# A change to a kernel

A Trainium2 kernel in Tile for eight cores. Each change is traced through the code before it is run; then its result is given, and at the end why.

## The inputs

From the reference program:

~~~python
kernel_name = 'mk_metaformer_d2_conv_nhwc256_r4_7118b2'
~~~

The reference program's inputs, by name, type and shape, before any split over the cores:

~~~text
x: bfloat16 [8, 56, 56, 64]
L0_conv_qkv_w: bfloat16 [192, 64]
L0_conv_qkv_b: bfloat16 [192]
L0_conv_lepe_w: bfloat16 [64, 1, 3, 3]
L0_conv_lepe_b: bfloat16 [64]
L0_conv_out_w: bfloat16 [64, 64]
L0_conv_out_b: bfloat16 [64]
L0_ffn_router_w: bfloat16 [8, 64]
L0_ffn_w1: bfloat16 [8, 64, 64]
L0_ffn_b1: bfloat16 [8, 64]
L0_ffn_w2: bfloat16 [8, 64, 64]
L0_ffn_b2: bfloat16 [8, 64]
L1_conv_kernel: bfloat16 [3, 3, 64, 64]
L1_ffn_gate_w: bfloat16 [64, 8]
L1_ffn_gate_b: bfloat16 [8]
L1_ffn_W1: bfloat16 [8, 64, 128]
L1_ffn_b1: bfloat16 [8, 128]
L1_ffn_W2: bfloat16 [8, 128, 64]
L1_ffn_b2: bfloat16 [8, 64]
~~~

## The kernel

This version passes the check below.

~~~python
import numpy as np
from contextlib import ExitStack
from concourse import mybir
import concourse.bass as bass
F32 = mybir.dt.float32
BF = mybir.dt.bfloat16
F16 = mybir.dt.float16
U32 = mybir.dt.uint32
ALU = mybir.AluOpType
AF = mybir.ActivationFunctionType
AX = mybir.AxisListType
P, T, C = 112, 28, 64
NR = 49
HP = 58
GT = 448
def input_shard_spec():
    return {"x": (("core_a", "core_b", "hbm"), None, None, None)}
def _consts():
    ident = np.eye(128, dtype=np.float16)
    hm = np.zeros((64, 4), np.float32)
    ee = np.zeros((64, 4, 128), np.float32)
    for h in range(8):
        hm[h * 8:(h + 1) * 8, h % 4] = 1.0
        ee[h * 8:(h + 1) * 8, h // 2, (h % 2) * 64:(h % 2) * 64 + 64] = 1.0
    cen = (np.eye(64) - np.ones((64, 64)) / 64).astype(np.float16)
    return ident, hm, ee, cen
def kernel(tc, ins, outs):
    nc = tc.nc
    out = outs[0]
    V, S, G, PE, SP = nc.vector, nc.scalar, nc.gpsimd, nc.tensor, nc.sync
    ident_n, hm_n, ee_n, cen_n = _consts()
    c_ident = nc.inline_tensor(ident_n, name="c_ident")
    c_hm = nc.inline_tensor(hm_n, name="c_hm")
    c_ee = nc.inline_tensor(ee_n, name="c_ee")
    c_cen = nc.inline_tensor(cen_n, name="c_cen")
    NOSYNC = mybir.DependencyInfo(mybir.DependencyClass.NoSync, mybir.DependencyReason.DATA)
    def after(a, b):
        tc.add_manual_dep(a.ins, b.ins.name, NOSYNC, reason="order")
    with ExitStack() as st:
        cp = st.enter_context(tc.sbuf_pool(name="cp", bufs=1))
        def load(shape, dt, src, name, eng=SP):
            t = cp.tile(shape, dt, name=name)
            eng.dma_start(out=t[:], in_=src)
            return t
        x = cp.tile([P, T, C], BF, name="x_bf")
        xsrc = ins["x"][:, :, :, :].flatten().rearrange("(t p c) -> p t c", p=P, t=T)
        for g in range(4):
            (SP, S)[g % 2].dma_start(out=x[:, g * 7:g * 7 + 7, :], in_=xsrc[:, g * 7:g * 7 + 7, :])
        ident = load([128, 128], F16, c_ident[:, :], "ident")
        wqkv = load([64, 3, 64], BF, ins["L0_conv_qkv_w"][:, :].rearrange("(w o) c -> o w c", o=64), "wqkv")
        wqT_b = cp.tile([65, 3, 64], BF, name="wqT_b")
        SP.dma_start(out=wqT_b[64:65, :, :], in_=ins["L0_conv_qkv_b"][:].rearrange("(o w c) -> o w c", o=1, w=3))
        hm = load([64, 4], F32, c_hm[:, :], "hm")
        ee32 = load([64, 4, 128], F32, c_ee[:, :, :], "ee32")
        cen = load([64, 64], F16, c_cen[:, :], "cen")
        wo = load([64, 64], BF, ins["L0_conv_out_w"][:, :], "wo")
        lw = load([64, 9], BF, ins["L0_conv_lepe_w"][:, :, :, :].rearrange("c a h w -> c (a h w)"), "lw")
        lb = load([64, 1], BF, ins["L0_conv_lepe_b"][:].rearrange("(c o) -> c o", o=1), "lb")
        ob = load([64, 1], BF, ins["L0_conv_out_b"][:].rearrange("(c o) -> c o", o=1), "ob")
        rw = load([8, 64], BF, ins["L0_ffn_router_w"][:, :], "rw")
        w1a = cp.tile([65, 8, 64], BF, name="w1a")
        SP.dma_start(out=w1a[0:64], in_=ins["L0_ffn_w1"][:, :, :].rearrange("e i o -> i e o"))
        SP.dma_start(out=w1a[64:65], in_=ins["L0_ffn_b1"][:, :].rearrange("(a e) o -> a e o", a=1))
        w2a = load([128, 4, 64], BF, ins["L0_ffn_w2"][:, :, :].rearrange("(p two) h d -> (two h) p d", two=2), "w2a")
        b2a = load([8, 64], BF, ins["L0_ffn_b2"][:, :], "b2a")
        kw = load([64, 9, 64], BF, ins["L1_conv_kernel"][:, :, :, :].rearrange("a b i o -> i (a b) o"), "kw")
        gw = cp.tile([65, 8], BF, name="gw")
        SP.dma_start(out=gw[0:64], in_=ins["L1_ffn_gate_w"][:, :])
        SP.dma_start(out=gw[64:65], in_=ins["L1_ffn_gate_b"][:].rearrange("(o e) -> o e", o=1))
        w1b = cp.tile([65, 8, 128], BF, name="w1b")
        SP.dma_start(out=w1b[0:64], in_=ins["L1_ffn_W1"][:, :, :].rearrange("e i o -> i e o"))
        SP.dma_start(out=w1b[64:65], in_=ins["L1_ffn_b1"][:, :].rearrange("(a e) o -> a e o", a=1))
        w2b = load([128, 8, 64], BF, ins["L1_ffn_W2"][:, :, :].rearrange("e h d -> h e d"), "w2b")
        b2b = load([8, 64], BF, ins["L1_ffn_b2"][:, :], "b2b")
        def h16(src, shape, name, eng=G):
            t = cp.tile(shape, F16, name=name)
            eng.tensor_copy(t[:], src[:])
            return t
        wqkv_h = h16(wqkv, [64, 3, 64], "wqkv_h", V)
        wo_h = h16(wo, [64, 64], "wo_h")
        wo_p = cp.tile([64, 2, 4, 8], F16, name="wo_p")
        G.tensor_copy(wo_p[:], wo[:].rearrange("o (p two d) -> o two p d", two=2, d=8))
        rw_h = h16(rw, [8, 64], "rw_h")
        w1a_h = h16(w1a, [65, 8, 64], "w1a_h")
        w2a_h = h16(w2a, [128, 4, 64], "w2a_h")
        b2a_h = h16(b2a, [8, 64], "b2a_h")
        gw_h = h16(gw, [65, 8], "gw_h")
        w1b_h = h16(w1b, [65, 8, 128], "w1b_h")
        w2b_h = h16(w2b, [128, 8, 64], "w2b_h")
        b2b_h = h16(b2b, [8, 64], "b2b_h")
        lw_f = cp.tile([64, 9], F32, name="lw_f")
        G.tensor_copy(lw_f[:], lw[:])
        lb_h = h16(lb, [64, 1], "lb_h")
        identb = cp.tile([128, 128], BF, name="identb")
        G.tensor_copy(identb[:], ident[:])
        kb = cp.tile([64, 9, 64], F16, name="kb")
        G.tensor_scalar(kb[:], kw[:], 0.0, 2.0, ALU.is_ge, ALU.mult)
        G.tensor_scalar(kb[:], kb[:], -1.0, None, ALU.add)
        mhalf = cp.tile([128, T], F32, name="mhalf")
        G.memset(mhalf[:], -0.5)
        wqT = cp.tile([65, 3, 64], F16, name="wqT")
        wqTf = cp.tile([65, 2, 64], F32, name="wqTf")
        woT = cp.tile([64, 64], F16, name="woT")
        woTp = cp.tile([32, 2, 64], F16, name="woTp")
        rwT = cp.tile([64, 8], F16, name="rwT")
        at = cp.tile([64, 9, 64], F16, name="at")
        bcol = cp.tile([64, 1], F32, name="bcol")
        bdiag = cp.tile([128, 4, 128], BF, name="bdiag")
        nb3 = cp.tile([128, 4], F32, name="nb3")
        vT = cp.tile([64, HP * HP], F16, name="vT")
        V.memset(vT[:], 0.0)
        vTs = vT[:].rearrange("c (h w) -> c h w", w=HP)
        zT = cp.tile([64, HP * HP], F16, name="zT")
        G.memset(zT[:], 0.0)
        zTs = zT[:].rearrange("c (h w) -> c h w", w=HP)
        kT = cp.tile([64, NR * 64], F16, name="kT")
        qm = cp.tile([64, NR, 4, 64], F16, name="qm")
        va = cp.tile([64, NR, 4, 17], F16, name="va")
        G.memset(va[:, :, :, 16:17], 1.0)
        idx = cp.tile([NR, 8], U32, name="idx")
        def rstd_(var, eps, pool, n):
            rs = pool.tile([P, n], F32, name="rs")
            G.tensor_scalar(rs[:], var, 1.0 / C, eps, ALU.mult, ALU.add)
            G.tensor_tensor(out=rs[:], in0=rs[:], in1=mhalf[0:P, 0:n], op=ALU.pow)
            return rs
        with tc.psum_pool(name="ps1", bufs=2) as ps, tc.sbuf_pool(name="lnp", bufs=1) as lnp:
            for w in range(3):
                pt = ps.tile([64, 64], F16, name="ptw")
                PE.transpose(pt[:], wqkv_h[:, w, :], ident[0:64, 0:64])
                V.tensor_copy(wqT[0:64, w, :], pt[:])
            V.tensor_copy(wqT[64:65], wqT_b[64:65])
            V.tensor_copy(wqTf[:], wqT[:, 0:2, :])
            pt = ps.tile([64, 64], F16, name="ptw")
            PE.transpose(pt[:], wo_h[:], ident[0:64, 0:64])
            S.copy(woT[:], pt[:])
            for par in range(2):
                pt = ps.tile([32, 64], F16, name="ptw")
                PE.transpose(pt[:], wo_p[:, par].rearrange("o p d -> o (p d)"), ident[0:64, 0:64])
                S.copy(woTp[:, par, :], pt[:])
            pt = ps.tile([64, 8], F16, name="ptw")
            PE.transpose(pt[:], rw_h[:], ident[0:8, 0:8])
            S.copy(rwT[:], pt[:])
            xn = lnp.tile([P, T, C], F16, name="xn")
            xR = lnp.tile([65, NR, 64], F16, name="xR")
            G.memset(xR[64:65], 1.0)
            qT = lnp.tile([64, NR * 64], F16, name="qT")
            for g in range(4):
                sl = slice(g * 7, g * 7 + 7)
                sm = lnp.tile([P, 7], F32, name="sm", bufs=2)
                xc = lnp.tile([P, 7, C], F32, name="xc", bufs=2)
                sq = lnp.tile([P, 7, C], F32, name="sq", bufs=2)
                vr = lnp.tile([P, 7], F32, name="vr", bufs=2)
                V.tensor_reduce(sm[:], x[:, sl, :], AX.X, ALU.add)
                V.tensor_scalar(sm[:], sm[:], 1.0 / C, None, ALU.mult)
                V.tensor_tensor(out=xc[:], in0=x[:, sl, :], in1=sm[:].unsqueeze(2).broadcast_to([P, 7, C]), op=ALU.subtract)
                S.activation(sq[:], xc[:], AF.Square)
                V.tensor_reduce(vr[:], sq[:], AX.X, ALU.add)
                rs = rstd_(vr[:], 1e-6, lnp, 7)
                V.tensor_tensor(out=xn[:, sl, :], in0=xc[:], in1=rs[:].unsqueeze(2).broadcast_to([P, 7, C]), op=ALU.mult)
            xr = lnp.tile([65, NR], F32, name="xr")
            G.memset(xr[64:65, :], 64.0)
            qa = lnp.tile([64, 7, 2], F32, name="qa")
            for hr in range(7):
                pt = ps.tile([64, 4, P], F16, name="ptp")
                for j in range(4):
                    PE.transpose(pt[:, j, :], xn[:, hr * 4 + j, :], ident[0:P, 0:P])
                S.copy(xR[0:64, hr * 7:hr * 7 + 7, :].rearrange("c wr (hp wp) -> c hp wr wp", wp=8),
                       pt[:].rearrange("c t p -> c (t p)").rearrange("c (hp wr wp) -> c hp wr wp", hp=8, wp=8))
                reg = xR[:, hr * 7:hr * 7 + 7, :]
                V.tensor_reduce(xr[0:64, hr * 7:hr * 7 + 7], reg[0:64], AX.X, ALU.add)
                for which, dst in ((0, qT), (1, kT)):
                    pq = ps.tile([64, GT], F32, name="pq")
                    PE.matmul(pq[:], wqT[:, which, :], reg)
                    S.copy(dst[:, hr * GT:(hr + 1) * GT], pq[:])
                    V.tensor_reduce(qa[:, hr, which:which + 1], dst[:, hr * GT:(hr + 1) * GT], AX.X, ALU.max,
                                    apply_absolute_value=True)
                for h in range(4):
                    V.tensor_scalar(qm[:, hr * 7:hr * 7 + 7, h, :], qT[:, hr * GT:(hr + 1) * GT].rearrange("c (r q) -> c r q", q=64),
                                    hm[:, h:h + 1], 0.125, ALU.mult, ALU.mult)
                pv = ps.tile([64, 7, 64], F32, name="pq")
                for wr in range(7):
                    PE.matmul(pv[:, wr, :], reg[:, wr], wqT[:, 2, :])
                S.copy(va[:, hr * 7:hr * 7 + 7, :, 0:16], pv[:].rearrange("q r (p c) -> q r p c", c=16))
            qr = lnp.tile([64, 2, NR], F32, name="qr")
            for w in range(2):
                pr = ps.tile([64, NR], F32, name="pq")
                PE.matmul(pr[:], wqTf[:, w, :], xr[:])
                V.tensor_scalar(qr[:, w, :], pr[:], 1.0 / 64, None, ALU.mult)
            pa = ps.tile([NR, NR], F32, name="pq")
            PE.matmul(pa[:], qr[:, 0, :], qr[:, 1, :])
            ar = lnp.tile([NR, NR], F32, name="ar")
            V.tensor_copy(ar[:], pa[:])
            am = lnp.tile([NR, 8], F32, name="am")
            V.max(am[:], ar[:])
            V.max_index(idx[:], am[:], ar[:])
            qx = lnp.tile([64, 2], F32, name="qx")
            V.tensor_reduce(qx[:], qa[:].rearrange("c g k -> c k g"), AX.X, ALU.max)
            qp = lnp.tile([64, 1], F32, name="qp")
            V.tensor_tensor(out=qp[:], in0=qx[:, 0:1], in1=qx[:, 1:2], op=ALU.mult)
            V.tensor_scalar(qp[:], qp[:], 0.255, 1e-6, ALU.mult, ALU.add)
            pB = ps.tile([128, 4], F32, name="pq")
            for p in range(4):
                PE.matmul(pB[:, p:p + 1], ee32[:, p, :], qp[:])
            bb = lnp.tile([128, 4], BF, name="bb")
            V.tensor_copy(bb[:], pB[:])
            V.tensor_scalar(nb3[:], bb[:], -3.0000015, None, ALU.mult)
            bbf = lnp.tile([128, 4], F32, name="bbf")
            V.tensor_copy(bbf[:], bb[:])
            for p in range(4):
                V.tensor_scalar(bdiag[:, p, :], identb[:], bbf[:, p:p + 1], None, ALU.mult)
            for hr in range(7):
                pq = ps.tile([64, GT], F32, name="pq")
                PE.matmul(pq[:], wqT[:, 2, :], xR[:, hr * 7:hr * 7 + 7, :].rearrange("c wr (hp wp) -> c hp wr wp", wp=8))
                S.copy(vTs[:, 1 + 8 * hr:9 + 8 * hr, 1:57], pq[:].rearrange("c (h w) -> c h w", w=56))
            for k in range(9):
                G.tensor_scalar(at[:, k, :], woT[:], lw_f[:, k:k + 1], None, ALU.mult)
            pb = ps.tile([64, 1], F32, name="pq")
            PE.matmul(pb[:], woT[:], lb_h[:])
            V.tensor_tensor(out=bcol[:], in0=pb[:], in1=ob[:], op=ALU.add)
        xo = cp.tile([P, 7, 4, C], BF, name="xo")
        yTa, yTb = [], []
        for i in range(3):
            ta = cp.tile([65, GT], F16, name="yTa%d" % i)
            G.memset(ta[64:65], 1.0)
            yTa.append(ta)
            tb = cp.tile([65, GT], F16, name="yTb%d" % i)
            G.memset(tb[64:65], 1.0)
            yTb.append(tb)
        pss = st.enter_context(tc.psum_pool(name="pss", bufs=1))
        aw = st.enter_context(tc.sbuf_pool(name="aw", bufs=2))
        pw = st.enter_context(tc.sbuf_pool(name="pw", bufs=2))
        dr = st.enter_context(tc.tile_pool(name="dr", bufs=2, space=bass.MemoryType.DRAM))
        NU = 98
        kgs, vgs, U, pog, aTg, x1g, x2g, x3g, cwA, cwB = ({} for _ in range(10))
        def gather(r):
            kg = aw.tile([64, 4, 64], F16, name="kg", bufs=5)
            vg = aw.tile([128, 2, 4, 17], F16, name="vg", bufs=8)
            for i in range(4):
                rv = SP.value_load(idx[r:r + 1, i:i + 1], min_val=0, max_val=NR - 1)
                SP.dma_start(out=kg[:, i, :], in_=kT[:, bass.ds(rv * 64, 64)])
                SP.dma_start(out=vg[(i % 2) * 64:(i % 2) * 64 + 64, i // 2, :, :], in_=va[:, bass.ds(rv, 1), :, :])
            kgs[r], vgs[r] = kg, vg
        def scores(u):
            r, b = divmod(u, 2)
            d = {"sp": pss.tile([128, 2, 256], F32, name="sp", bufs=4)}
            for j in range(2):
                PE.matmul(d["sp"][:, j, :], qm[b * 32:b * 32 + 32, r, 2 * j:2 * j + 2, :], kgs[r][b * 32:b * 32 + 32],
                          start=(j == 0), stop=True, skip_group_check=True)
            d["mk"] = aw.tile([128, 2, 32], F32, name="mk", bufs=5)
            d["nm"] = aw.tile([128, 2], F32, name="nm", bufs=5)
            d["nm2"] = aw.tile([128, 2], F32, name="nm2", bufs=5)
            d["et"] = aw.tile([128, 2], F32, name="et", bufs=4)
            d["e"] = aw.tile([128, 2, 256], F32, name="e", bufs=6)
            U[u] = d
        def mx(u, it):
            for j in range(2):
                V.max(U[u]["mk"][:, j, it * 8:it * 8 + 8], U[u]["sp"][:, j, :])
        def sgn(u, it):
            d = U[u]
            sg = aw.tile([128, 2, 256], BF, name="sg", bufs=6)
            for j in range(2):
                S.activation(sg[:, j, :], d["sp"][:, j, :], AF.Sign, bias=d["mk"][:, j, it * 8 + 7:it * 8 + 8], scale=-1.0)
            for j in range(2):
                PE.matmul(d["sp"][:, j, :], bdiag[:, 2 * (u % 2) + j, :], sg[:, j, :], start=False, stop=True, skip_group_check=True)
        def first(u):
            d = U[u]
            mx(u, 0)
            V.tensor_scalar(d["nm"][:], d["mk"][:, :, 0], -1.0, None, ALU.mult)
            G.tensor_tensor(out=d["nm2"][:], in0=d["nm"][:], in1=nb3[:, 2 * (u % 2):2 * (u % 2) + 2], op=ALU.add)
            for j in range(2):
                S.activation(d["e"][:, j, :], d["sp"][:, j, :], AF.Exp, bias=d["nm"][:, j:j + 1])
            sgn(u, 0)
        def last(u):
            d = U[u]
            mx(u, 3)
            V.tensor_tensor(out=d["et"][:], in0=d["mk"][:, :, 31], in1=d["nm2"][:], op=ALU.add)
        def eexp(u):
            S.activation(U[u]["et"][:], U[u]["et"][:], AF.Exp)
        def mask(u, j):
            d = U[u]
            if j == 0:
                d["mm"] = aw.tile([128, 2, 256], F16, name="mm")
                d["pp"] = aw.tile([128, 2, 256], F16, name="pp", bufs=3)
            G.tensor_scalar(d["mm"][:, j, :], d["e"][:, j, :], d["et"][:, j:j + 1], None, ALU.is_ge)
            G.tensor_tensor(out=d["pp"][:, j, :], in0=d["mm"][:, j, :], in1=d["e"][:, j, :], op=ALU.mult)
        def ptr(u):
            d = U[u]
            pT = pss.tile([128, 2, 2, 128], F16, name="pT")
            for j in range(2):
                for hf in range(2):
                    PE.transpose(pT[:, hf, j, :], d["pp"][:, j, hf * 128:hf * 128 + 128], ident[:])
            d["pT"] = pT
        def pcopy(u):
            d = U[u]
            d["pTs"] = aw.tile([128, 2, 2, 128], F16, name="pTs")
            V.tensor_copy(d["pTs"][:], d["pT"][:])
        def pvm(u):
            r, b = divmod(u, 2)
            g, k = divmod(r, 7)
            if u % 14 == 0:
                pog[g] = pw.tile([128, 7, 4, 17], F32, name="po")
            d = U[u]
            d["pv"] = pss.tile([128, 2, 17], F32, name="pT")
            for j in range(2):
                for hf in range(2):
                    PE.matmul(d["pv"][:, j, :], d["pTs"][:, hf, j, :], vgs[r][:, hf, 2 * b + j, :],
                              start=(hf == 0), stop=(hf == 1))
        def pvc(u):
            r, b = divmod(u, 2)
            g, k = divmod(r, 7)
            V.tensor_copy(pog[g][:, k, 2 * b:2 * b + 2, :], U[u]["pv"][:])
            U.pop(u)
        def norm(g):
            po = pog[g]
            rec = pw.tile([128, 7, 4, 1], F32, name="rec", bufs=1)
            V.reciprocal(rec[:], po[:, :, :, 16:17])
            o = pw.tile([128, 7, 4, 8], F16, name="o")
            for par in range(2):
                sl = slice(par * 64, par * 64 + 64)
                V.tensor_tensor(out=o[sl], in0=po[sl, :, :, par * 8:par * 8 + 8],
                                in1=rec[sl].broadcast_to([64, 7, 4, 8]), op=ALU.mult)
            oT = pss.tile([32, 7, 2, 64], F16, name="pst", bufs=2)
            for k in range(7):
                PE.transpose(oT[:, k].rearrange("c a q -> c (a q)"), o[:, k].rearrange("q p d -> q (p d)"), ident[:])
            yield 2
            aT = pw.tile([32, 7, 2, 64], F16, name="aT")
            S.copy(aT[:], oT[:])
            aTg[g] = aT
        def ln_tok(xT_, eps, src):
            pc = pss.tile([P, 4, C], F32, name="pst", bufs=2)
            for j in range(4):
                PE.matmul(pc[:, j, :], xT_[:, j * P:(j + 1) * P], cen[:])
            yield 2
            cc_ = pw.tile([P, 4, C], F32, name="cc_")
            V.tensor_copy(cc_[:], pc[:])
            sq = pw.tile([P, 4, C], F32, name="sq")
            S.activation(sq[:], cc_[:], AF.Square)
            yield 2
            vr = pw.tile([P, 4], F32, name="vr")
            V.tensor_reduce(vr[:], sq[:], AX.X, ALU.add)
            rs = rstd_(vr[:], eps, pw, 4)
            yield 3
            V.tensor_tensor(out=src[:], in0=cc_[:], in1=rs[:].unsqueeze(2).broadcast_to([P, 4, C]), op=ALU.mult)
        def transp4(src, dst, n=C):
            pt = pss.tile([n, 4, P], F16, name="pst", bufs=2)
            for j in range(4):
                PE.transpose(pt[:, j, :], src[:, j, :], ident[0:P, 0:P])
            yield 2
            S.copy(dst, pt[:].rearrange("c t p -> c (t p)"))
        def router(yT_, kk, rhs, renorm, res):
            pl = pss.tile([P, 4, 8], F32, name="pst", bufs=2)
            for j in range(4):
                PE.matmul(pl[:, j, :], yT_[0:kk, j * P:(j + 1) * P], rhs)
            sh = [P, 4, 8]
            def tl(name, shape=sh, dt=F32):
                return pw.tile(shape, dt, name=name)
            lg, e1, e2, l2, ex = tl("lg"), tl("e1"), tl("e2"), tl("l2"), tl("ex")
            m1, z, p1, p2, d2 = (tl(n, [P, 4]) for n in ("m1", "z", "p1", "p2", "d2"))
            cw = tl("cw", sh, F16)
            def bc(a):
                return a[:].unsqueeze(2).broadcast_to(sh)
            yield 2
            V.tensor_copy(lg[:], pl[:])
            V.tensor_reduce(m1[:], lg[:], AX.X, ALU.max)
            V.tensor_tensor(out=ex[:], in0=lg[:], in1=bc(m1), op=ALU.subtract)
            V.tensor_scalar(e1[:], ex[:], 0.0, None, ALU.is_ge)
            S.activation(ex[:], ex[:], AF.Exp)
            yield 2
            V.scalar_tensor_tensor(out=l2[:], in0=e1[:], scalar=-2.0, in1=ex[:], op0=ALU.mult, op1=ALU.add)
            V.tensor_reduce(z[:], ex[:], AX.X, ALU.add)
            V.tensor_reduce(d2[:], l2[:], AX.X, ALU.max)
            V.reciprocal(p1[:], z[:])
            V.tensor_tensor(out=e2[:], in0=l2[:], in1=bc(d2), op=ALU.is_equal)
            if renorm:
                V.scalar_tensor_tensor(out=z[:], in0=d2[:], scalar=1.0, in1=p1[:], op0=ALU.add, op1=ALU.mult)
                yield 1
                V.tensor_tensor(out=p2[:], in0=d2[:], in1=p1[:], op=ALU.mult)
                V.tensor_scalar(z[:], z[:], 1e-12, None, ALU.max)
                V.reciprocal(z[:], z[:])
                V.tensor_tensor(out=p1[:], in0=p1[:], in1=z[:], op=ALU.mult)
                V.tensor_tensor(out=p2[:], in0=p2[:], in1=z[:], op=ALU.mult)
            else:
                V.tensor_tensor(out=p2[:], in0=d2[:], in1=p1[:], op=ALU.mult)
            yield 1
            V.tensor_tensor(out=e1[:], in0=e1[:], in1=bc(p1), op=ALU.mult)
            V.tensor_tensor(out=e2[:], in0=e2[:], in1=bc(p2), op=ALU.mult)
            V.tensor_tensor(out=cw[:], in0=e1[:], in1=e2[:], op=ALU.add)
            cwT = pw.tile([8, GT], F16, name="cwT", bufs=4)
            yield from transp4(cw, cwT[:], 8)
            cd = dr.tile([8, GT], F16, name="cd", bufs=4)
            S.dma_start(out=cd[:], in_=cwT[:])
            res.append((cwT, cd))
        def stA(g):
            px = pss.tile([64, GT], F32, name="pacc")
            for k in range(9):
                PE.matmul(px[:], at[:, k, :], vTs[:, 8 * g + k // 3:8 * g + k // 3 + 8, k % 3:k % 3 + 56],
                          start=(k == 0), stop=False, skip_group_check=True)
                if k % 3 == 2:
                    yield 1
            for j in range(4):
                PE.matmul(px[:, j * P:(j + 1) * P], x[:, 4 * g + j, :], identb[0:P, 0:P], start=False, stop=False, skip_group_check=True)
            yield from norm(g)
            for par in range(2):
                PE.matmul(px[:], woTp[:, par, :], aTg[g][:, :, par, :].rearrange("c wr (hp wp) -> c hp wr wp", wp=8),
                          start=False, stop=(par == 1), skip_group_check=True)
            yield 2
            x1 = pw.tile([64, GT], F16, name="x1", bufs=3)
            S.activation(x1[:], px[:], AF.Identity, bias=bcol[:])
            y = pw.tile([P, 4, C], F16, name="yA")
            yield from ln_tok(x1, 1e-5, y)
            yT = yTa[g % 3]
            yield from transp4(y, yT[0:64, :])
            res = []
            yield from router(yT, 64, rwT[:], True, res)
            cwT, cd = res[0]
            cb = pw.tile([128, 4, GT], F16, name="cbA")
            for two in range(2):
                S.dma_start(out=cb[two * 64:two * 64 + 64],
                            in_=cd[:].rearrange("(u two) n -> two u n", two=2)[two].unsqueeze(0).broadcast_to([64, 4, GT]))
            x1g[g], cwA[g] = x1, (cwT, cb)
        def moe_core(nu, w1f, w2, b2, yT, cws, resid, fin):
            cwT, cb = cws
            pa = pss.tile([64, GT], F32, name="pacc")
            ph, hT, hs = {}, {}, {}
            for u in range(nu + 2):
                if u < nu:
                    ph[u] = pss.tile([128, GT], F32, name="pst", bufs=2)
                    PE.matmul(ph[u][:], w1f(u), yT[:])
                if u == 0:
                    for i, rr in enumerate(resid):
                        PE.matmul(pa[:], ident[0:64, 0:64], rr, start=(i == 0), stop=False)
                    PE.matmul(pa[:], b2[:], cwT[:], start=False, stop=False)
                v = u - 1
                if 0 <= v < nu:
                    hT[v] = pw.tile([128, GT], F16, name="hT", bufs=3)
                    S.activation(hT[v][:], ph[v][:], AF.Gelu)
                v = u - 2
                if 0 <= v:
                    hs[v] = pw.tile([128, GT], F16, name="hs", bufs=3)
                    V.tensor_tensor(out=hs[v][:], in0=hT[v][:], in1=cb[:, v, :], op=ALU.mult)
                    PE.matmul(pa[:], w2[:, v, :], hs[v][:], start=False, stop=(v == nu - 1))
                yield 1
            fin(pa)
        def stB(g):
            x2 = pw.tile([64, GT], F16, name="x2", bufs=4)
            x2g[g] = x2
            yield from moe_core(4, lambda u: w1a_h[:, 2 * u:2 * u + 2, :], w2a_h, b2a_h, yTa[g % 3], cwA[g],
                                [x1g[g][:], yTa[g % 3][0:64, :]], lambda pa: S.copy(x2[:], pa[:]))
        def stB2(g):
            z = pw.tile([P, 4, C], F16, name="yB")
            yield from ln_tok(x2g[g], 1e-6, z)
            yield from transp4(z, zTs[:, 1 + 8 * g:9 + 8 * g, 1:57])
        def stC(g):
            px = pss.tile([64, GT], F32, name="pacc")
            for k in range(9):
                PE.matmul(px[:], kb[:, k, :], zTs[:, 8 * g + k // 3:8 * g + k // 3 + 8, k % 3:k % 3 + 56],
                          start=(k == 0), stop=False)
                if k % 3 == 2:
                    yield 1
            PE.matmul(px[:], ident[0:64, 0:64], x2g[g][:], start=False, stop=True)
            yield 2
            x3 = pw.tile([64, GT], F16, name="x3", bufs=3)
            S.copy(x3[:], px[:])
            y = pw.tile([P, 4, C], F16, name="yC")
            yield from ln_tok(x3, 1e-5, y)
            yT = yTb[g % 3]
            yield from transp4(y, yT[0:64, :])
            res = []
            yield from router(yT, 65, gw_h[:], False, res)
            cwT, cd = res[0]
            cb = pw.tile([128, 8, GT], F16, name="cbB")
            S.dma_start(out=cb[:], in_=cd[:].unsqueeze(0).broadcast_to([128, 8, GT]))
            x3g[g], cwB[g] = x3, (cwT, cb)
        def stD(g):
            xf = pw.tile([64, GT], F16, name="xf")
            yield from moe_core(8, lambda u: w1b_h[:, u, :], w2b_h, b2b_h, yTb[g % 3], cwB[g], [x3g[g][:]],
                                lambda pa: S.copy(xf[:], pa[:]))
            pt = pss.tile([P, 4, C], F16, name="pst", bufs=2)
            xv = xf[:].rearrange("c (p j) -> c j p", j=4)
            for j in range(4):
                PE.transpose(pt[:, j, :], xv[:, j, :], ident[0:64, 0:64])
            yield 2
            V.tensor_copy(xo[:, g], pt[:])
        def run(*gens):
            for gn in gens:
                yield from gn
        LA = 4
        active, wins = [], []
        def pump():
            for ent in list(active):
                ent[1] -= 1
                while ent[1] <= 0:
                    n = next(ent[0], None)
                    if n is None:
                        active.remove(ent)
                        break
                    ent[1] = n
        def wpump(n):
            for _ in range(n):
                while wins and next(wins[0], 0) == 0:
                    wins.pop(0)
        with tc.manual_schedule():
            for r in range(LA):
                gather(r)
            scores(0)
            for s in range(NU + 7):
                g, k = divmod(s, 14)
                if s % 2 == 0 and s // 2 + LA < NR:
                    gather(s // 2 + LA)
                ok = lambda u: 0 <= u < NU
                if k == 0 and g >= 2:
                    wins += [stB(g - 2)] + ([stD(g - 4)] if g >= 4 else [])
                if k == 7 and g >= 1:
                    active.append([stA(g - 1), 1])
                if k == 1 and g >= 2:
                    active.append([run(stB2(g - 2), *([stC(g - 3)] if g >= 3 else [])), 1])
                if ok(s - 4):
                    mask(s - 4, 0)
                if ok(s):
                    first(s)
                pump()
                if ok(s - 3):
                    last(s - 3)
                    eexp(s - 3)
                if ok(s - 6):
                    pcopy(s - 6)
                    pvm(s - 6)
                if ok(s + 1):
                    scores(s + 1)
                pump()
                wpump(6)
                if ok(s - 4):
                    mask(s - 4, 1)
                if ok(s - 2):
                    mx(s - 2, 2)
                    sgn(s - 2, 2)
                pump()
                wpump(6)
                if ok(s - 1):
                    mx(s - 1, 1)
                    sgn(s - 1, 1)
                if ok(s - 6):
                    pvc(s - 6)
                if ok(s - 5):
                    ptr(s - 5)
                pump()
                wpump(99)
            while active:
                pump()
        order = [stA(6), stB(5), stD(3), stB2(5), stC(4), stB(6), stD(4), stB2(6), stC(5), stC(6), stD(5), stD(6)]
        for gn in order:
            for _ in gn:
                pass
        with tc.sbuf_pool(name="fin", bufs=1) as fp:
            every = fp.tile([P, 8, 7, 4 * C], BF, name="every")
            with tc.collective(replica_groups=[list(range(8))], shared_outs=[every[:]], sems=1) as cc:
                (recv,) = cc.sems
                cc.remote_dma_broadcast_einops(every[:].rearrange("p r g f -> p r (g f)"), xo[:].rearrange("p g j c -> p (g j c)"),
                                               remote_sem=recv, repeat="R p f -> S p R f")
                cc.wait_inc(recv, 16, acquire=[every[:]])
            ov = out[:, :, :, :].rearrange("b h w c -> b (h w c)").rearrange("b (g p f) -> b p g f", g=7, p=P)
            for b in range(8):
                (SP, S)[b % 2].dma_start(out=ov[b], in_=every[:, b])
~~~

## The check

Each version is built for the chip and then run in the instruction-level simulator with its race detector on. The run must end, and the outputs must be finite and agree with the reference within bounds. A version can fail by a data race, a semaphore race, a deadlock, NaN or inf, wrong values, a read of memory that it has not written, or a refusal by the build. The simulator fills memory that was never written with NaN and refuses most reads of bytes that still belong to an earlier tile. Tile gives a tile its slot at its first write; tiles of one tag take their slots in the order in which the code first writes them, while other ready work may be reordered; a deadlock over slots is found when the kernel is built.

## Change 1, to the kernel above

~~~diff
--- before.py
+++ after.py
@@ -231,6 +231,7 @@
         pw = st.enter_context(tc.sbuf_pool(name="pw", bufs=2))
         dr = st.enter_context(tc.tile_pool(name="dr", bufs=2, space=bass.MemoryType.DRAM))
         NU = 98
+        lock = []
         kgs, vgs, U, pog, aTg, x1g, x2g, x3g, cwA, cwB = ({} for _ in range(10))
         def gather(r):
             kg = aw.tile([64, 4, 64], F16, name="kg", bufs=5)
@@ -391,11 +392,14 @@
             S.dma_start(out=cd[:], in_=cwT[:])
             res.append((cwT, cd))
         def stA(g):
+            while lock:
+                yield 1
+            lock.append(1)
             px = pss.tile([64, GT], F32, name="pacc")
             for k in range(9):
                 PE.matmul(px[:], at[:, k, :], vTs[:, 8 * g + k // 3:8 * g + k // 3 + 8, k % 3:k % 3 + 56],
                           start=(k == 0), stop=False, skip_group_check=True)
-                if k % 3 == 2:
+                if k % 2 == 1:
                     yield 1
             for j in range(4):
                 PE.matmul(px[:, j * P:(j + 1) * P], x[:, 4 * g + j, :], identb[0:P, 0:P], start=False, stop=False, skip_group_check=True)
@@ -406,6 +410,7 @@
             yield 2
             x1 = pw.tile([64, GT], F16, name="x1", bufs=3)
             S.activation(x1[:], px[:], AF.Identity, bias=bcol[:])
+            lock.clear()
             y = pw.tile([P, 4, C], F16, name="yA")
             yield from ln_tok(x1, 1e-5, y)
             yT = yTa[g % 3]
@@ -420,9 +425,12 @@
             x1g[g], cwA[g] = x1, (cwT, cb)
         def moe_core(nu, w1f, w2, b2, yT, cws, resid, fin):
             cwT, cb = cws
+            while lock:
+                yield 1
+            lock.append(1)
             pa = pss.tile([64, GT], F32, name="pacc")
             ph, hT, hs = {}, {}, {}
-            for u in range(nu + 2):
+            for u in range(nu + 3):
                 if u < nu:
                     ph[u] = pss.tile([128, GT], F32, name="pst", bufs=2)
                     PE.matmul(ph[u][:], w1f(u), yT[:])
@@ -432,15 +440,16 @@
                     PE.matmul(pa[:], b2[:], cwT[:], start=False, stop=False)
                 v = u - 1
                 if 0 <= v < nu:
-                    hT[v] = pw.tile([128, GT], F16, name="hT", bufs=3)
+                    hT[v] = pw.tile([128, GT], F16, name="hT", bufs=4)
                     S.activation(hT[v][:], ph[v][:], AF.Gelu)
-                v = u - 2
+                v = u - 3
                 if 0 <= v:
                     hs[v] = pw.tile([128, GT], F16, name="hs", bufs=3)
                     V.tensor_tensor(out=hs[v][:], in0=hT[v][:], in1=cb[:, v, :], op=ALU.mult)
                     PE.matmul(pa[:], w2[:, v, :], hs[v][:], start=False, stop=(v == nu - 1))
                 yield 1
             fin(pa)
+            lock.clear()
         def stB(g):
             x2 = pw.tile([64, GT], F16, name="x2", bufs=4)
             x2g[g] = x2
@@ -451,16 +460,20 @@
             yield from ln_tok(x2g[g], 1e-6, z)
             yield from transp4(z, zTs[:, 1 + 8 * g:9 + 8 * g, 1:57])
         def stC(g):
+            while lock:
+                yield 1
+            lock.append(1)
             px = pss.tile([64, GT], F32, name="pacc")
             for k in range(9):
                 PE.matmul(px[:], kb[:, k, :], zTs[:, 8 * g + k // 3:8 * g + k // 3 + 8, k % 3:k % 3 + 56],
                           start=(k == 0), stop=False)
-                if k % 3 == 2:
+                if k % 2 == 1:
                     yield 1
             PE.matmul(px[:], ident[0:64, 0:64], x2g[g][:], start=False, stop=True)
             yield 2
             x3 = pw.tile([64, GT], F16, name="x3", bufs=3)
             S.copy(x3[:], px[:])
+            lock.clear()
             y = pw.tile([P, 4, C], F16, name="yC")
             yield from ln_tok(x3, 1e-5, y)
             yT = yTb[g % 3]
@@ -503,16 +516,16 @@
             for r in range(LA):
                 gather(r)
             scores(0)
-            for s in range(NU + 7):
+            for s in range(NU + 8):
                 g, k = divmod(s, 14)
                 if s % 2 == 0 and s // 2 + LA < NR:
                     gather(s // 2 + LA)
                 ok = lambda u: 0 <= u < NU
-                if k == 0 and g >= 2:
+                if k == 1 and g >= 2:
                     wins += [stB(g - 2)] + ([stD(g - 4)] if g >= 4 else [])
-                if k == 7 and g >= 1:
+                if k == 5 and g >= 1:
                     active.append([stA(g - 1), 1])
-                if k == 1 and g >= 2:
+                if k == 2 and g >= 2:
                     active.append([run(stB2(g - 2), *([stC(g - 3)] if g >= 3 else [])), 1])
                 if ok(s - 4):
                     mask(s - 4, 0)
@@ -528,14 +541,14 @@
                 if ok(s + 1):
                     scores(s + 1)
                 pump()
-                wpump(6)
+                wpump(5)
                 if ok(s - 4):
                     mask(s - 4, 1)
                 if ok(s - 2):
                     mx(s - 2, 2)
                     sgn(s - 2, 2)
                 pump()
-                wpump(6)
+                wpump(5)
                 if ok(s - 1):
                     mx(s - 1, 1)
                     sgn(s - 1, 1)
@@ -547,7 +560,7 @@
                 wpump(99)
             while active:
                 pump()
-        order = [stA(6), stB(5), stD(3), stB2(5), stC(4), stB(6), stD(4), stB2(6), stC(5), stC(6), stD(5), stD(6)]
+        order = [stB(6), stD(4), stB2(6), stC(5), stC(6), stD(5), stD(6)]
         for gn in order:
             for _ in gn:
                 pass
~~~

### Trace

1. Hunks in order.
   - `lock = []` is a Python list that exists only while the code is traced. It emits no instruction.
   - stA takes the lock before `px` (tag pacc, one buffer), yields at `k % 2 == 1`, and clears the lock after x1.
   - moe_core takes the lock, runs `range(nu + 3)`, gives hT 4 buffers, multiplies at `v = u - 3`, and clears after `fin(pa)`.
   - stC takes the lock, gets the same yield change, and clears after x3.
   - The main loop runs to NU+8. The wins start at k==1, stA at k==5 and stB2/stC at k==2, with `wpump(5)` used twice.
   - The tail order loses stA(6), stB(5), stD(3), stB2(5) and stC(4).

2. Does the new loop still trace each removed tail item once?
   - s runs 0..105, so the last window is g=7, k=0..7.
   - wins at k==1 gives g=2..7: stB(0..5) and stD(0..3).
   - k==2 gives stB2(0..5) and stC(0..4).
   - k==5 gives g=1..7: stA(0..6), the last at s=103.
   - The tail adds stB(6), stD(4), stB2(6), stC(5), stC(6), stD(5) and stD(6).
   - Every stage therefore has indices 0..6 exactly once. The old code traced stB(5), stD(3), stB2(5) and stC(4) twice, since s=98 and s=99 already started them, so only repeats went. stA(6), which old k==7 never reached, now starts at s=103.
   - xo[:, 0..6] is fully written.

3. Can the lock spin for ever at trace time?
   - Holders are stA until x1, stC until x3, and moe_core until `fin`. Each clears on its own path without needing another holder.
   - In pump(), a `yield 1` under the lock sets the count to 1 and leaves the inner while, so each pump polls once.
   - In wpump, `next(wins[0], 0) == 0` sees 1 and does not pop. At most 99 polls pass in a call, and the next s tries again.
   - `while active: pump()` keeps advancing the holder.
   - In the tail one generator runs at a time, and moe_core and stC leave the lock empty. No endless spin is found.

4. Pump counts for a full window, four pumps per s, pump 1 at k=2.
   - stB2: ln_tok yields 2+2+3 and transp4 yields 2, so stC begins at pump 10 and takes the lock.
   - Its conv yields come at k=1,3,5,7, which are pumps 10, 11, 12 and 13. Pump 14 finishes the conv and yields 2. Pump 16 (k=5, fourth pump) copies x3 and clears.
   - stA, appended at k=5, polls at pumps 13 to 15. At pump 16 the list visits stC first, so stA then takes the lock.
   - stA conv takes pumps 16 to 19, norm starts at 20, woTp at 22, and x1 with clear at 24. The ln_tok tail and transp4 start at 31, the router at 33, and the end is pump 41 (k=12).
   - stC's router starts at 25 and ends about 32.
   - At the next k=1 nothing is active, so the wins find the lock free.

5. Does stA's norm read `po` before pvc has written it, now that stA starts two steps earlier?
   - The last u of group g-1 is 14g-1, and `pvc(s - 6)` handles it at s=14g+5, which is k=5, before the fourth pump.
   - Worst case is g=1 or 2, where no stC holds the lock: conv yields use all four pumps of s=14g+5, and norm comes at the first pump of s=14g+6.
   - For g=7: pvc(97) is at s=103, and norm(6) is at pump 20 from s=100, the last pump of s=104.
   - The two former conv yields would not have changed this order either. The po writer precedes its reader in every window.

6. Are the wins' inputs ready?
   - stB(g-2) at s=14g+1 reads x1g and cwA when its generator starts. stA(g-2) ended by about k=12 of window g-1.
   - stD(g-4) reads cwB from stC(g-4), ended by about k=10 of window g-1.
   - Steps in wins: stB has 7 and stD 11, 18 in all. `wpump(5)` twice and `wpump(99)` drain them within s=14g+1.
   - stB2(g-2) starts at s=14g+2 and finds `x2g[g - 2]` written. stC(g-3) follows stB2(g-2) in the same run, so zT rows up to 8(g-3)+9 exist.

7. moe_core by hand, nu=4.
   - u=0: ph[0], then the resid and b2 matmuls, the first with `start=(i == 0)`.
   - u=1: ph[1], Gelu 0. u=2: ph[2], Gelu 1. u=3: ph[3], Gelu 2, mult 0.
   - u=4: Gelu 3, mult 1. u=5: mult 2. u=6: mult 3 with stop.
   - v=u-3 reaches nu-1 at u=nu+2, so no expert is lost and hT[v] always exists before its use.
   - For nu=8 the last is u=10, v=7.

8. Slots over tags.
   - hT: at step u, hT[u-1] is written while hT[u-3] and hT[u-2] are unread, three live in four buffers. Reuse of hT[v-4] needs its multiply, traced at step v-1, before the write at v+1.
   - ph: ph[u] needs ph[u-2] released, and that Gelu is traced at step u-1.
   - pst has two buffers. moe runs alone at k=1. With stC and stA both active each holds at most one unread pst tile (stC 16–18, 23–25, 25–27, 30–32; stA 20–22, 24–26, 31–33), so at most two. No release is traced after a third write.
   - pacc has one buffer. Users take the lock before the first write and clear after the S read, so tracing order is write, read, next write. This closes the slot question rather than opening a cycle.
   - cc_, sq, rs and the router tiles have two buffers and at most one user in each of the two active generators.

9. Longer-lived tiles.
   - cwT and cd have 4 buffers and about two live.
   - x2 has 4: stC(g-3) reads x2g[g-3] after x2(g-2) is made.
   - In the tail stD(4) precedes stC(5) and stC(6), so cbB (2 buffers) never needs a third live tile.
   - yTa and yTb rotate by 3, and each consumer comes in the next window.
   - po has 2, and norm(g) comes well before pog[g+2].

10. SBUF: the change adds one hT buffer, 448×2 = 896 bytes per partition. A rough sum at the `fin` pool is cp about 84 KB, aw 32 KB, pw 60 KB, every 28.7 KB: near 204.6 thousand bytes against about 208 KiB usable (the Trainium skill's SBUF page). About 8 KB remains, so the growth fits.

11. Accumulation in pacc: the skill's PSUM page says a first_mm clears the whole bank's bits in its quadrants. With groups serialised by the lock and the single slot, no second start falls inside an open group, and the reordered yields leave the flags as they were.

12. Weighing: no fault was found. The riskiest new access is norm's read of `po` after the earlier stA start. It is closed by the conv yields at `k % 2 == 1`, which put norm after `pvc(s - 6)`. The remaining risk is a slot cycle from the shifted overlap, which step 8 counts as absent. The forecast is that the version passes.

Verdict before the run: it passes the check (chance of passing: 93 in 100).

### Result

The version passed the check.

## Why change 1 passed

A near version deadlocked:

~~~text
concourse.bass_interp.DeadlockException: Deadlock detected!
Tile pacc_4653 (needed by I-4654, InstMatmult from kernel.py::396) is waiting for a slot of tag 'pacc' (without tag= or offset=, a tile's tag is its name) of pool 'pss' (bufs=1); all of that tag's slots are held by pacc_4565.
Tile kg_4765 (needed by I-4776, InstDMACopy from kernel.py::240) is waiting for a slot of tag 'kg' (without tag= or offset=, a tile's tag is its name) of pool 'aw' (bufs=5); all of that tag's slots are held by kg_3868, kg_4057, kg_4215, kg_4417, kg_4591.
If the tiles on a line above must be live at the same time, raise bufs= for their tag or give some of them another tag.
[cut]
~~~

From that version to this one (the hunks that bear on the fault; 2 others are left out):

~~~diff
--- before.py
+++ after.py
@@ -232,4 +232,5 @@
         dr = st.enter_context(tc.tile_pool(name="dr", bufs=2, space=bass.MemoryType.DRAM))
         NU = 98
+        lock = []
         kgs, vgs, U, pog, aTg, x1g, x2g, x3g, cwA, cwB = ({} for _ in range(10))
         def gather(r):
@@ -392,9 +393,13 @@
             res.append((cwT, cd))
         def stA(g):
+            while lock:
+                yield 1
+            lock.append(1)
             px = pss.tile([64, GT], F32, name="pacc")
             for k in range(9):
                 PE.matmul(px[:], at[:, k, :], vTs[:, 8 * g + k // 3:8 * g + k // 3 + 8, k % 3:k % 3 + 56],
                           start=(k == 0), stop=False, skip_group_check=True)
-                yield 1
+                if k % 2 == 1:
+                    yield 1
             for j in range(4):
                 PE.matmul(px[:, j * P:(j + 1) * P], x[:, 4 * g + j, :], identb[0:P, 0:P], start=False, stop=False, skip_group_check=True)
@@ -406,4 +411,5 @@
             x1 = pw.tile([64, GT], F16, name="x1", bufs=3)
             S.activation(x1[:], px[:], AF.Identity, bias=bcol[:])
+            lock.clear()
             y = pw.tile([P, 4, C], F16, name="yA")
             yield from ln_tok(x1, 1e-5, y)
@@ -451,13 +461,18 @@
             yield from transp4(z, zTs[:, 1 + 8 * g:9 + 8 * g, 1:57])
         def stC(g):
+            while lock:
+                yield 1
+            lock.append(1)
             px = pss.tile([64, GT], F32, name="pacc")
             for k in range(9):
                 PE.matmul(px[:], kb[:, k, :], zTs[:, 8 * g + k // 3:8 * g + k // 3 + 8, k % 3:k % 3 + 56],
                           start=(k == 0), stop=False)
-                yield 1
+                if k % 2 == 1:
+                    yield 1
             PE.matmul(px[:], ident[0:64, 0:64], x2g[g][:], start=False, stop=True)
             yield 2
             x3 = pw.tile([64, GT], F16, name="x3", bufs=3)
             S.copy(x3[:], px[:])
+            lock.clear()
             y = pw.tile([P, 4, C], F16, name="yC")
             yield from ln_tok(x3, 1e-5, y)
@@ -507,9 +522,9 @@
                     gather(s // 2 + LA)
                 ok = lambda u: 0 <= u < NU
-                if k == 0 and g >= 2:
+                if k == 1 and g >= 2:
                     wins += [stB(g - 2)] + ([stD(g - 4)] if g >= 4 else [])
-                if k == 4 and g >= 1:
+                if k == 5 and g >= 1:
                     active.append([stA(g - 1), 1])
-                if k == 1 and g >= 2:
+                if k == 2 and g >= 2:
                     active.append([run(stB2(g - 2), *([stC(g - 3)] if g >= 3 else [])), 1])
                 if ok(s - 4):
~~~

The weakest place is tag `pacc` in pool `pss`: one slot (`bufs=1`), shared by stA, stC and moe_core, with stC and stA pumped in turn. stB2's run first gets pump 1, so stC opens its tile at pump 10 and copies it out at pump 16. stA, started three steps later, is first pumped at 13, inside that span. `while lock:` makes it poll until stC's `lock.clear()`, which follows `S.copy(x3[:], px[:])`, so its first matmul is traced after the reader that frees the slot.

The near version has no lock and yields after each of nine taps. There stC holds its tile from pump 10 to pump 21, while stA, also three steps later (`k == 4` against `k == 1`), writes at pump 13. Its matmul then sits ahead of stC's remaining ones on the in-order PE queue and waits for a slot that is freed only after they and the `S.copy` behind them have run. The message reports this wait: pacc_4653 waits for the slot held by pacc_4565. By the hunk header `@@ -392,9`, `kernel.py::396` in the near version is stA's `PE.matmul(px[:], at[:, k, :]`, so 4653 is stA's tile. The message does not name the holder's generator; by the pump count 4565 is stC's tile. The kg line likely follows from the same stop. Shorter yields without the lock would still overlap, pumps 10 to 16 against 13 (not run).

In the starting kernel, stA came at `k == 7`, after stC's copy. The build found the cycle, so no program reached a chip.

The trace in hindsight. The forecast was right, by the right cause: step 4's pump count with step 8's "Users take the lock before the first write and clear after the S read". Recounted, pumps 10, 16, 24 and 41 hold.
Step 5 is false in "The two former conv yields": `k % 3 == 2` gives three, at k=2, 5 and 8; the order still holds, since norm would fall on the fourth pump of that step, after pvc.
Step 6 is false in "stD 11, 18 in all": stD also has the `yield 2` after its transposes, so 12, and 19 in all; `wpump(99)` still drains them. Its "about k=10" holds as a bound: stC ends at pump 32, in k=9.
The pass settles step 12's doubt about a slot cycle.

To carry over. When interleaved generators share a one-slot PSUM tag, count by pumps where each first writes its tile and where its last reader is traced. In a `tc.manual_schedule()` region, check that no other generator's first write falls between, or that a trace-time lock covers that span.
